# A change to a kernel

A Trainium2 kernel in Tile for eight cores. Each change is traced through the code before it is run; then its result is given, and at the end why.

## The inputs

From the reference program:

~~~python
kernel_name = 'mk_seq_preln_d2_jaxref_r8_6f1332'
~~~

The reference program's inputs, by name, type and shape, before any split over the cores:

~~~text
L0_attn_x: bfloat16 [16, 256, 128]
L0_attn_w_qkv: bfloat16 [384, 128]
L0_attn_w_o: bfloat16 [128, 128]
L0_ffn_wf: bfloat16 [128, 128]
L0_ffn_uf: bfloat16 [128, 128]
L0_ffn_bf: bfloat16 [128]
L0_ffn_wi: bfloat16 [128, 128]
L0_ffn_ui: bfloat16 [128, 128]
L0_ffn_bi: bfloat16 [128]
L0_ffn_wc: bfloat16 [128, 128]
L0_ffn_uc: bfloat16 [128, 128]
L0_ffn_bc: bfloat16 [128]
L0_ffn_wo: bfloat16 [128, 128]
L0_ffn_uo: bfloat16 [128, 128]
L0_ffn_bo: bfloat16 [128]
L0_ffn_in_c: bfloat16 [128]
L1_attn_Wq: bfloat16 [128, 128]
L1_attn_Wk: bfloat16 [128, 128]
L1_attn_Wv: bfloat16 [128, 128]
L1_attn_Wo: bfloat16 [128, 128]
L1_ffn_gate_w: bfloat16 [64, 128]
L1_ffn_gate_bias: bfloat16 [64]
L1_ffn_We_gate: bfloat16 [64, 128, 64]
L1_ffn_We_up: bfloat16 [64, 128, 64]
L1_ffn_We_down: bfloat16 [64, 64, 128]
L1_ffn_Ws_gate: bfloat16 [128, 64]
L1_ffn_Ws_up: bfloat16 [128, 64]
L1_ffn_Ws_down: bfloat16 [64, 128]
~~~

## The kernel

This version passes the check below. Parts that the changes do not touch are left out, as marked.

~~~python
import numpy as np
import concourse.bass as bass
from concourse import mybir
from concourse.masks import make_identity
F32, BF, FP = mybir.dt.float32, mybir.dt.bfloat16, mybir.dt.float16
AF, ALU, AX = mybir.ActivationFunctionType, mybir.AluOpType, mybir.AxisListType
GROUPS = [list(range(8))]
EPS = 1e-5
def input_shard_spec():
    return {}
def _positions():
    eps = float(np.finfo(np.float32).eps)
    idx = np.arange(256, dtype=np.float32)
    scale = (1.0 / (10000.0 ** (np.arange(0, 8, 2, dtype=np.float32) / 8) + eps)).astype(np.float32)
    ang = (idx[:, None] * scale[None, :]).astype(np.float32)
    pos = np.stack([np.sin(ang), np.cos(ang)], axis=-1).reshape(256, 8)
    return np.ascontiguousarray(np.tile(pos.T, (16, 1))).astype(np.float32)
def kernel(tc, ins, outs):
    nc = tc.nc
    out = outs[0]
    mm = nc.tensor.matmul
    with (
# ... lines 23 to 26 left out
    ):
        def psS(name):
            return pp.tile([128, 2, 512], F32, name=name, tag="S", bufs=3)
        def psM(shape, dt, name):
            return pp.tile(shape, dt, name=name, tag="M", bufs=2)
        def after(dma, inst, why):
            tc.add_manual_dep(
                dma.ins, inst.ins.name,
                mybir.DependencyInfo(mybir.DependencyClass.Sync, mybir.DependencyReason.DATA), reason=why,
            )
        with tc.manual_schedule(engines={mybir.EngineType.PE, mybir.EngineType.Activation, mybir.EngineType.DVE}):
            x = ins["L0_attn_x"]
            raw = cp.tile([128, 10, 128], BF, name="raw")
            W = {n: i for i, n in enumerate(("wv", "wo0", "wi", "wf", "wc", "ui", "uf", "uc", "wo", "uo"))}
# ... lines 41 to 43 left out
            xo = cp.tile([128, 4, 128], BF, name="xo")
            xs = cp.tile([128, 4, 128], BF, name="xs")
# ... lines 46 to 51 left out
            rows = cp.tile([1, 4, 128], BF, name="rows")
            for i, k in enumerate(("bi", "bf", "bc")):
                nc.sync.dma_start(out=rows[:, i, :], in_=ins["L0_ffn_" + k][:].unsqueeze(0))
            inc = cp.tile([128, 1], BF, name="inc")
# ... lines 56 to 58 left out
            gwr = cp.tile([64, 128], BF, name="gwr")
            nc.sync.dma_start(out=gwr[:], in_=ins["L1_ffn_gate_w"][:, :])
            nc.sync.dma_start(out=rows[:, 3, :], in_=ins["L0_ffn_bo"][:].unsqueeze(0))
            sqkvo = cp.tile([128, 4, 128], BF, name="sqkvo")
            for i, k in enumerate(("Wq", "Wk", "Wv", "Wo")):
                nc.sync.dma_start(out=sqkvo[:, i, :], in_=ins["L1_attn_" + k][:, :])
            gbias = cp.tile([128, 64], BF, name="gbias")
            nc.sync.dma_start(out=gbias[:], in_=ins["L1_ffn_gate_bias"][:].unsqueeze(0).broadcast_to([128, 64]))
            wsg = cp.tile([128, 2, 64], BF, name="wsg")
            nc.sync.dma_start(out=wsg[:, 0, :], in_=ins["L1_ffn_Ws_gate"][:, :])
            nc.sync.dma_start(out=wsg[:, 1, :], in_=ins["L1_ffn_Ws_up"][:, :])
            wsd = cp.tile([64, 128], BF, name="wsd")
            nc.sync.dma_start(out=wsd[:], in_=ins["L1_ffn_Ws_down"][:, :])
            epst = cp.tile([128, 1], F32, name="epst")
            nc.vector.memset(epst[:], EPS)
            warm = cp.tile([128, 2], F32, name="warm")
            nc.scalar.activation(warm[:, 0:1], epst[:], AF.Sqrt)
            idf = cp.tile([128, 128], F32, name="idf")
# ... lines 77 to 79 left out
            mhalf = cp.tile([128, 4], F32, name="mhalf")
            nc.gpsimd.memset(mhalf[:], -0.5)
            idb = cp.tile([128, 128], BF, name="idb")
            idh = cp.tile([128, 128], FP, name="idh")
            nc.vector.tensor_copy(idb[:], idf[:])
            nc.vector.tensor_copy(idh[:], idf[:])
            onesr = cp.tile([1, 128], BF, name="onesr")
            nc.vector.memset(onesr[:], 1.0)
            wT = {}
            def evac(n, src, scale, eng, dt=BF):
                t = cp.tile([128, 128], dt, name="T_" + n)
                if eng == "v":
                    nc.vector.tensor_scalar(out=t[:], in0=src, scalar1=float(scale), scalar2=None, op0=ALU.mult)
                else:
                    nc.scalar.activation(t[:], src, AF.Copy, scale=float(scale))
                wT[n] = t
            def rstd(rs, mv, sl, name):
                n = sl.stop - sl.start
                ve = wp.tile([128, n], F32, name="ve_" + name)
                nc.gpsimd.tensor_scalar(out=ve[:], in0=mv[:, sl, 1], scalar1=EPS, scalar2=1.0, op0=ALU.add, op1=ALU.mult)
                nc.gpsimd.tensor_tensor(rs[:, sl], ve[:], mhalf[:, 0:n], op=ALU.pow)
            def stat(mv, i, src, name):
                st = wp.tile([128, 6], F32, name=name)
                nc.vector.bn_stats(out=st[:], in_=src)
                nc.vector.bn_aggr(out=mv[:, i, :], in_=st[:])
            def center(dst, src, mv, rs, i):
                nc.vector.tensor_scalar(
                    out=dst, in0=src, scalar1=mv[:, i, 0:1], scalar2=rs[:, i : i + 1], op0=ALU.subtract, op1=ALU.mult
                )
            wvs = wp.tile([128, 6], F32, name="wvs")
            wvm = wp.tile([128, 2], F32, name="wvm")
            nc.vector.bn_stats(out=wvs[:], in_=raw[:, 0, :])
            nc.vector.bn_aggr(out=wvm[:], in_=wvs[:])
            wvc = wp.tile([128, 128], FP, name="wvc")
            nc.vector.tensor_scalar(out=wvc[:], in0=raw[:, 0, :], scalar1=wvm[:, 0:1], scalar2=None, op0=ALU.subtract)
            mv1 = wp.tile([128, 4, 2], F32, name="mv1")
            R = wp.tile([128, 4], FP, name="R")
            sd1 = wp.tile([128, 4], F32, name="sd1")
            for i in range(4):
                stat(mv1, i, xo[:, i, :], f"ln1_{i}")
            nc.scalar.activation(sd1[:], mv1[:, :, 1], AF.Sqrt, bias=epst[:])
            nc.scalar.activation(warm[:, 1:2], epst[:], AF.Tanh)
            with nc.allow_low_precision("fp16 token weights"):
                nc.vector.reciprocal(R[:], sd1[:])
            stA = psS("stA")
# ... lines 125 to 128 left out
            def tpraw(*names):
                for n in names:
                    nc.tensor.transpose(tpw[:, W[n] - 1, :], raw[:, W[n], :], idb[:])
            tpraw("wo0")
            evac("wo0", tpw[:, 0, :], 1.0, "a")
            mm(Mp, wvc[:], wT["wo0"][:], start=True, stop=True, skip_group_check=True)
# ... lines 135 to 139 left out
            umine = wp.tile([128, 2], FP, name="umine")
            nc.vector.tensor_copy(umine[:], gp)
            vall = wp.tile([128, 8, 2], FP, name="vall")
# ... lines 143 to 146 left out
            for j in range(4):
                mm(x1s[:, j, :], idh[:], xs[:, j, :], start=(j == 0), stop=False, skip_group_check=True)
# ... lines 149 to 153 left out
            brow = cp.tile([1, 3, 128], BF, name="brow")
            nc.vector.tensor_scalar(out=brow[:, 0:2, :], in0=rows[:, 0:2, :], scalar1=0.5, scalar2=None, op0=ALU.mult)
            nc.vector.tensor_copy(brow[:, 2, :], rows[:, 2, :])
            st = lp.tile([128, 4, 32], F32, name="st", tag="st")
            pv = lp.tile([128, 2, 32], FP, name="pv", tag="pv")
# ... lines 159 to 162 left out
            for k, s in (("ui", 0.125), ("uf", 0.125), ("uc", 0.25)):
                evac(k + "w", tpw[:, W[k] - 1, :], s, "a")
            vt = wp.tile([128, 4, 4, 32], FP, name="vt")
            vallf = vall[:].rearrange("p r b -> p (r b)")
            mv2 = wp.tile([128, 4, 2], F32, name="mv2")
            rs2 = wp.tile([128, 4], F32, name="rs2")
            xn2 = wp.tile([128, 4, 128], FP, name="xn2")
            xT2p = psM([128, 4, 128], FP, "xT2p")
            xT2 = wp.tile([128, 4, 128], FP, name="xT2")
            G = [psS("G0"), psS("G1")]
            def gview(j):
                return G[j // 2][:, j % 2, :].rearrange("p (t s c) -> p t s c", t=4, s=4)
            for j in range(4):
                for s in range(3):
                    mm(gview(j)[:, :, s, :], brow[:, s, :], onesr[:], start=(s == 0), stop=False, skip_group_check=True)
            vtc = []
            def f_vt(j):
                vtc.append(nc.vector.tensor_copy(vt[:, j, :, :], vallf[:, 4 * j : 4 * j + 4].unsqueeze(2).broadcast_to([128, 4, 32])))
                mm(x1s[:, j, :], vt[:, j, :, :].rearrange("p t s -> p (t s)"), wT["M"][:], start=False, stop=True, skip_group_check=True)
            def f_stat(j):
                stat(mv2, j, x1s[:, j, :], f"ln2_{j}")
                rstd(rs2, mv2, slice(j, j + 1), f"2{j}")
            def f_xn(j):
                center(xn2[:, j, :], x1s[:, j, :], mv2, rs2, j)
                nc.tensor.transpose(xT2p[:, j, :], xn2[:, j, :], idh[:])
                nc.scalar.copy(xT2[:, j, :], xT2p[:, j, :])
            def f_G(j):
                for s, n in enumerate(("wi", "wf", "wc")):
                    mm(gview(j)[:, :, s, :], wT[n][:], xT2[:, j, :], start=False, stop=(s == 2), skip_group_check=True)
            f_vt(0)
            f_stat(0)
            f_xn(0)
            f_G(0)
            wg = cp.tile([128, 64, 64], BF, name="wg")
            wu = cp.tile([128, 64, 64], BF, name="wu")
            wd = cp.tile([128, 16, 2, 128], BF, name="wd")
# ... lines 199 to 205 left out
            pos32 = cp.tile([128, 256], F32, name="pos32")
            kmask = cp.tile([128, 4], F32, name="kmask")
# ... lines 208 to 212 left out
            posT = cp.tile([128, 256], FP, name="posT")
            nc.gpsimd.tensor_copy(posT[:], pos32[:])
            tri = cp.tile([128, 128], BF, name="tri")
# ... lines 216 to 219 left out
            va = wp.tile([128, 2, 2, 16, 9], BF, name="va")
            nc.gpsimd.memset(va[:], 1.0)
            gwT = cp.tile([128, 64], F32, name="gwT")
            x1 = wp.tile([128, 4, 128], F32, name="x1")
            mv2o = wp.tile([128, 4, 2], F32, name="mv2o")
            rs2o = wp.tile([128, 4], F32, name="rs2o")
            xn2o = wp.tile([128, 4, 128], FP, name="xn2o")
            xT2o = wp.tile([128, 4, 128], FP, name="xT2o")
            own = {}
            def f_w1():
                t = own["tpw2"] = psM([128, 4, 128], BF, "tpw2")
                nc.tensor.transpose(t[:, 0, :], raw[:, W["wo"], :], idb[:])
                nc.tensor.transpose(t[:, 1, :], raw[:, W["uo"], :], idb[:])
                nc.tensor.transpose(t[:, 2, 0:64], gwr[:], idb[0:64, 0:64])
                evac("wo", t[:, 0, :], 1.0, "a")
                evac("uov", t[:, 1, :], 0.5, "a")
            def f_w2():
                t = own["tpw2"]
                evac("uow", t[:, 1, :], 0.25, "a")
                nc.scalar.copy(gwT[:], t[:, 2, 0:64])
            def f_x1(i):
                if i == 0:
                    own["x1p"] = psM([128, 4, 128], F32, "x1p")
                t = own["x1p"]
                mm(t[:, i, :], idh[:], xo[:, i, :], start=(i == 0), stop=False, skip_group_check=True)
                mm(t[:, i, :], umine[:, i // 2 : i // 2 + 1].broadcast_to([128, 128]), wT["M"][:], start=False, stop=True, skip_group_check=True)
                nc.scalar.copy(x1[:, i, :], t[:, i, :])
            def f_ostat(i):
                stat(mv2o, i, x1[:, i, :], f"ln2o_{i}")
                if i % 2:
                    rstd(rs2o, mv2o, slice(i - 1, i + 1), f"2o{i}")
            def f_oxn(i):
                if i == 0:
                    own["xT"] = psM([128, 4, 128], FP, "xT2op")
                    own["hp"] = psS("hp")
                center(xn2o[:, i, :], x1[:, i, :], mv2o, rs2o, i)
                nc.tensor.transpose(own["xT"][:, i, :], xn2o[:, i, :], idh[:])
                nc.scalar.copy(xT2o[:, i, :], own["xT"][:, i, :])
            def hv(i):
                return own["hp"][:, i // 2, 128 * (i % 2) : 128 * (i % 2) + 128]
            def f_hp(i):
                mm(hv(i), xT2o[:, i, :], wT["wo"][:], start=(i % 2 == 0), stop=False, skip_group_check=True)
                mm(hv(i), onesr[:], rows[:, 3, :], start=False, stop=False, skip_group_check=True)
            fill = {
                0: [lambda: f_vt(1)],
                1: [lambda: f_stat(1), lambda: f_vt(2)],
                2: [lambda: f_xn(1), lambda: f_vt(3)],
                3: [lambda: f_G(1), lambda: f_stat(2), f_w1],
                4: [lambda: f_xn(2), f_w2],
                5: [lambda: f_G(2), lambda: f_stat(3)],
                6: [lambda: f_xn(3), lambda: f_x1(0)],
                7: [lambda: f_G(3), lambda: f_x1(1), lambda: f_ostat(0)],
                8: [lambda: f_x1(2), lambda: f_ostat(1)],
                9: [lambda: f_x1(3), lambda: f_ostat(2)],
                10: [lambda: f_oxn(0)],
                11: [lambda: f_ostat(3), lambda: f_hp(0)],
                12: [lambda: f_oxn(1)],
                13: [lambda: f_oxn(2), lambda: f_hp(1)],
                14: [lambda: f_oxn(3), lambda: f_hp(2)],
            }
            for t in range(16):
# ... lines 281 to 285 left out
                nc.scalar.activation(st[:, 0:3, :], gv[:, 0:3, :], AF.Tanh)
                pv = lp.tile([128, 2, 32], FP, name="pv", tag="pv")
# ... lines 288 to 290 left out
                if t < 15:
                    st = lp.tile([128, 4, 32], F32, name="st", tag="st")
# ... lines 293 to 295 left out
                for f in fill.get(t, ()):
                    f()
            cT = wp.tile([128, 2, 8, 32], FP, name="cT")
# ... lines 299 to 304 left out
            x2 = wp.tile([128, 4, 128], F32, name="x2")
            h = wp.tile([128, 4, 128], F32, name="h")
            mv3 = wp.tile([128, 4, 2], F32, name="mv3")
            rs3 = wp.tile([128, 4], F32, name="rs3")
            xn3 = wp.tile([128, 4, 128], FP, name="xn3")
            xT3 = wp.tile([128, 2, 256], FP, name="xT3")
            qT = wp.tile([128, 2, 256], FP, name="qT")
            kM = wp.tile([128, 2, 4, 256], FP, name="kM")
            tp3, PQ = {}, {}
            def A_h(b):
                for i in (2 * b, 2 * b + 1):
                    for v, n in enumerate(("uov", "uow")):
                        mm(hv(i), cTf[:, v, i % 2 : 256 : 2], wT[n][:], start=False, stop=(v == 1), skip_group_check=True)
                return nc.scalar.activation(
                    h[:, 2 * b : 2 * b + 2, :].rearrange("p a d -> p (a d)"), own["hp"][:, b, 0:256], AF.Tanh
                )
            def A_x2(b):
                s2 = slice(2 * b, 2 * b + 2)
                nc.vector.tensor_add(x2[:, s2, :], x1[:, s2, :], h[:, s2, :])
                for i in (2 * b, 2 * b + 1):
                    stat(mv3, i, x2[:, i, :], f"ln3_{i}")
                rstd(rs3, mv3, s2, f"3{b}")
            def A_pos(b):
                PQ[b] = psS(f"pq{b}")
                for w in (1, 0):
                    mm(PQ[b][:, 0, 256 * w : 256 * w + 256], idh[:], posT[:], start=(w == 1), stop=False, skip_group_check=True)
            def A_xn(b, eng):
                tp3[b] = psM([128, 2, 128], FP, f"tp3{b}")
                for q in range(2):
                    i = 2 * b + q
                    center(xn3[:, i, :], x2[:, i, :], mv3, rs3, i)
                    nc.tensor.transpose(tp3[b][:, q, :], xn3[:, i, :], idh[:])
                dst = xT3[:, b, :].rearrange("c (p i) -> c i p", i=2)
                if eng == "a":
                    nc.scalar.copy(dst, tp3[b][:])
                else:
                    nc.vector.tensor_copy(dst, tp3[b][:])
            def A_qk(b):
                for w in (1, 0):
                    mm(PQ[b][:, 0, 256 * w : 256 * w + 256], sqkvo[:, w, :], xT3[:, b, :], start=False, stop=True, skip_group_check=True)
                for q in range(2):
                    mm(PQ[b][:, 1, 128 * q : 128 * q + 128], xT3[:, b, 128 * q : 128 * q + 128], sqkvo[:, 2, :], start=True, stop=True, skip_group_check=True)
            def A_q(b):
                nc.vector.tensor_copy(qT[:, b, :], PQ[b][:, 0, 0:256])
            def A_k(b, j, eng):
                if eng == "a":
                    nc.scalar.activation(kM[:, b, j, :], PQ[b][:, 0, 256:512], AF.Copy, scale=kmask[:, j : j + 1])
                else:
                    nc.vector.tensor_scalar(
                        out=kM[:, b, j, :], in0=PQ[b][:, 0, 256:512], scalar1=kmask[:, j : j + 1], scalar2=None, op0=ALU.mult
                    )
            def A_v(b, eng):
                src = PQ[b][:, 1, 0:256].rearrange("p (q h d) -> p q h d", q=2, h=16)
                if eng == "a":
                    nc.scalar.copy(va[:, b, :, :, 0:8], src)
                else:
                    nc.vector.tensor_copy(va[:, b, :, :, 0:8], src)
            units = [(b, j, gpair) for b in range(2) for j in range(4) for gpair in range(2)]
            S, P, O = {}, {}, {}
            def B_s(u):
                b, j, gpair = units[u]
                S[u] = psS(f"S{u}")
                for c in range(2):
                    for a in range(2):
                        r = slice(32 * (2 * gpair + a), 32 * (2 * gpair + a) + 32)
                        cols, q0 = (slice(0, 256), 0) if c == 0 else (slice(256, 384), 128)
                        mm(S[u][:, a, cols], kM[r, b, j, 128 * c : 128 * c + 128], qT[r, b, q0:], start=True, stop=True)
            def B_e(u):
                P[u] = lp.tile([128, 2, 384], BF, name="P", tag="P", bufs=6)
                nc.scalar.activation(P[u][:], S[u][:, :, 0:384], AF.Exp, scale=float(128.0**-0.5))
                for a in range(2):
                    dg = P[u][:, a, :].rearrange("p (c q) -> p c q", c=3)[:, 0:3:2, :]
                    if a:
                        nc.gpsimd.affine_select(
                            out=dg, in_=dg, pattern=[[0, 2], [1, 128]], compare_op=ALU.is_ge, fill=0.0, base=0,
                            channel_multiplier=-1,
                        )
                    else:
                        nc.vector.tensor_tensor(dg, dg, tri[:].unsqueeze(1).broadcast_to([128, 2, 128]), op=ALU.min)
            def B_o(u):
                b, j, gpair = units[u]
                if b not in O:
                    O[b] = psM([128, 2, 16, 9], F32, f"O{b}")
                o = O[b]
                for a in range(2):
                    hh = 4 * (2 * gpair + a) + j
                    mm(o[:, 0, hh, :], P[u][:, a, 0:128], va[:, b, 0, hh, :], start=True, stop=True, skip_group_check=True)
                    mm(o[:, 1, hh, :], P[u][:, a, 128:256], va[:, b, 0, hh, :], start=True, stop=False, skip_group_check=True)
                    mm(o[:, 1, hh, :], P[u][:, a, 256:384], va[:, b, 1, hh, :], start=False, stop=True, skip_group_check=True)
            x3 = wp.tile([128, 4, 128], F32, name="x3")
            mv4 = wp.tile([128, 4, 2], F32, name="mv4")
            rs4 = wp.tile([128, 4], F32, name="rs4")
            xn4 = wp.tile([128, 4, 128], F32, name="xn4")
            xT4 = wp.tile([128, 4, 128], BF, name="xT4")
            xT4f = wp.tile([128, 4, 128], F32, name="xT4f")
            cwd = [nc.dram_tensor(f"cwd{b}", [64, 256], BF) for b in range(2)]
            cwb = [cp.tile([128, 16, 256], BF, name=f"cwb{b}") for b in range(2)]
            def post(b):
                s2 = slice(2 * b, 2 * b + 2)
                rec = wp.tile([128, 2, 16], F32, name=f"rec{b}")
                nc.vector.reciprocal(rec[:], O[b][:, :, :, 8])
                on = wp.tile([128, 2, 128], FP, name=f"on{b}")
# ... lines 407 to 415 left out
                onT = wp.tile([128, 256], FP, name=f"onT{b}")
# ... lines 417 to 423 left out
                for i in (2 * b, 2 * b + 1):
                    stat(mv4, i, x3[:, i, :], f"ln4_{i}")
# ... lines 426 to 439 left out
                th = wp.tile([128, 2, 64], F32, name=f"th{b}")
                nc.scalar.activation(th[:], lg[:], AF.Tanh, scale=0.5)
                yield
                sc = wp.tile([128, 2, 64], F32, name=f"sc{b}")
                nc.vector.tensor_scalar(out=sc[:], in0=th[:], scalar1=0.5, scalar2=0.5, op0=ALU.mult, op1=ALU.add)
                sb = wp.tile([128, 2, 64], F32, name=f"sb{b}")
                nc.vector.tensor_add(sb[:], sc[:], gbias[:].unsqueeze(1).broadcast_to([128, 2, 64]))
                yield
                m8 = wp.tile([128, 16, 8], F32, name=f"m8{b}")
# ... lines 449 to 454 left out
                gs = wp.tile([128, 2, 8], F32, name=f"gs{b}")
                nc.vector.tensor_add(gs[:].rearrange("p q g -> p (q g)"), m8[:, :, 0], m8[:, :, 1])
                g8 = wp.tile([128, 2, 8], F32, name=f"g8{b}")
                pen = wp.tile([128, 2, 8], F32, name=f"pen{b}")
# ... lines 459 to 465 left out
                mk = wp.tile([128, 2, 64], F32, name=f"mk{b}")
# ... lines 467 to 473 left out
                t8 = wp.tile([128, 2, 8], F32, name=f"t8{b}")
                mr = wp.tile([128, 2, 64], F32, name=f"mr{b}")
                wsel = wp.tile([128, 2, 64], F32, name=f"wsel{b}")
                ssum = wp.tile([128, 2], F32, name=f"ssum{b}")
# ... lines 478 to 487 left out
                rsum = wp.tile([128, 2], F32, name=f"rsum{b}")
# ... lines 489 to 491 left out
                cw = wp.tile([128, 2, 64], BF, name=f"cw{b}")
# ... lines 493 to 499 left out
                cwT = wp.tile([64, 256], BF, name=f"cwT{b}")
# ... lines 501 to 503 left out
                for e in range(4):
                    nc.sync.dma_start(
                        out=cwb[b][32 * e : 32 * e + 32, :, :], in_=src[e, :, :].unsqueeze(0).broadcast_to([32, 16, 256])
                    )
            def step(g, n=1):
                for _ in range(n):
                    next(g, None)
            A_pos(0)
            A_pos(1)
            after(
# ... lines 514 to 517 left out
                A_h(0), "after the second exchange",
            )
            A_h(1)
            A_x2(0)
            A_x2(1)
            A_xn(0, "a")
# ... lines 524 to 527 left out
            B_e(0)
            A_k(0, 1, "v")
            A_v(0, "v")
            A_xn(1, "v")
            A_k(0, 2, "v")
            A_k(0, 3, "v")
            B_s(1)
            B_s(2)
            A_qk(1)
            p0 = post(0)
            todo = {1: [lambda: A_q(1), lambda: A_k(1, 0, "v")], 2: [lambda: A_k(1, 1, "v"), lambda: A_v(1, "v")],
                    3: [lambda: A_k(1, 2, "v")], 4: [lambda: A_k(1, 3, "v")]}
            for u in range(1, 16):
                B_e(u)
                for f in todo.get(u, ()):
                    f()
                if u + 2 < 16:
                    B_s(u + 2)
                B_o(u - 1)
                if u >= 9:
                    step(p0, 3)
# ... lines 549 to 551 left out
            oall = [cp.tile([128, 8, 256], BF, name=f"oall{b}") for b in range(2)]
            T, T2, y = {}, {}, {}
            def xf(b):
                return xT4[:, 2 * b : 2 * b + 2, :].rearrange("p a t -> p (a t)")
            def shared(b):
                y[b] = psM([128, 2, 128], F32, f"y{b}")
                GU = psS(f"GUs{b}")
                mm(GU[0:64, 0, 0:256], wsg[:, 0, :], xf(b), start=True, stop=True)
                mm(GU[0:64, 1, 0:256], wsg[:, 1, :], xf(b), start=True, stop=True)
                Ss = wp.tile([64, 256], BF, name=f"Ss{b}")
                nc.scalar.activation(Ss[:], GU[0:64, 0, 0:256], AF.Silu)
                Ts = wp.tile([64, 256], BF, name=f"Ts{b}")
                nc.vector.tensor_mul(Ts[:], GU[0:64, 1, 0:256], Ss[:])
                for q in range(2):
                    mm(y[b][:, q, :], Ts[:, q * 128 : q * 128 + 128], wsd[:], start=(q == 0), stop=False, skip_group_check=True)
            def C_up(n):
                b, i = divmod(n, 16)
                GU = psS(f"GU{n}")
                for w, bank in ((wg, 0), (wu, 1)):
                    wq = w[:, 4 * i : 4 * i + 4, :].rearrange("p e f -> p (e f)")
                    for k in range(2):
                        mm(GU[:, bank, 256 * k : 256 * k + 256], wq[:, k:256:2], xf(b), start=True, stop=True)
                Sg = lp.tile([128, 512], BF, name="Sg", tag="Sg", bufs=4)
                nc.scalar.activation(Sg[:], GU[:, 0, :], AF.Silu)
                T[n] = lp.tile([128, 2, 256], BF, name="T", tag="T", bufs=17)
                Tf = T[n][:].rearrange("p k t -> p (k t)")
                if n % 2 == 0:
                    U = lp.tile([128, 512], BF, name="U", tag="U", bufs=4)
                    nc.scalar.copy(U[:], GU[:, 1, :])
                    nc.vector.tensor_mul(Tf, U[:], Sg[:])
                else:
                    nc.vector.tensor_mul(Tf, GU[:, 1, :], Sg[:])
            def C_w(n):
                b, i = divmod(n, 16)
                T2[n] = lp.tile([128, 2, 256], BF, name="T2", tag="T2", bufs=8)
                eng = nc.gpsimd if n % 5 in (0, 2, 4) and n < 29 else nc.vector
                eng.tensor_mul(T2[n][:], T[n][:], cwb[b][:, i, :].unsqueeze(1).broadcast_to([128, 2, 256]))
            def C_down(n):
                b, i = divmod(n, 16)
                for k in range(2):
                    for q in range(2):
                        mm(y[b][:, q, :], T2[n][:, k, q * 128 : q * 128 + 128], wd[:, i, k, :], start=False, stop=(i == 15 and k == 1), skip_group_check=True)
            def store(b):
                om = wp.tile([128, 2, 128], BF, name=f"om{b}")
                nc.vector.tensor_add(om[:], y[b][:], x3[:, 2 * b : 2 * b + 2, :])
                with tc.collective(replica_groups=GROUPS, shared_outs=[oall[b][:]], sems=1) as cc:
                    (rs_,) = cc.sems
                    cc.remote_dma_broadcast_einops(oall[b][:], om[:].rearrange("p q d -> p (q d)"), remote_sem=rs_, repeat="R p f -> S p R f")
                    cc.wait_inc(rs_, 16, acquire=[oall[b][:]])
                nc.sync.dma_start(
                    out=out[:, :, :].rearrange("(r b) (p i) d -> b p r (i d)", b=2, i=2)[b], in_=oall[b][:]
                )
# ... lines 604 to 606 left out
            for n in range(32):
# ... lines 608 to 614 left out
                wt = 0 if n < 6 else min(32, n - 1, -(-(n - 5) * 30 // 24))
                dt = max(0, wt - 2)
# ... lines 617 to 632 left out
~~~

## The check

Each version is built for the chip and then run in the instruction-level simulator with its race detector on. The run must end, and the outputs must be finite and agree with the reference within bounds. A version can fail by a data race, a semaphore race, a deadlock, NaN or inf, wrong values, a read of memory that it has not written, or a refusal by the build. The simulator fills memory that was never written with NaN and refuses most reads of bytes that still belong to an earlier tile. Tile gives a tile its slot at its first write; tiles of one tag take their slots in the order in which the code first writes them, while other ready work may be reordered; a deadlock over slots is found when the kernel is built.

## Change 1, to the kernel above

~~~diff
--- before.py
+++ after.py
@@ -25,8 +25,9 @@
         tc.sbuf_pool(name="loop", bufs=3) as lp,
         tc.psum_pool(name="psum", bufs=1) as pp,
     ):
-        def psS(name):
-            return pp.tile([128, 2, 512], F32, name=name, tag="S", bufs=3)
+        big = pp.tile([128, 6, 512], F32, name="big")
+        def slot(k):
+            return big[:, 2 * (k % 3) : 2 * (k % 3) + 2, :]
         def psM(shape, dt, name):
             return pp.tile(shape, dt, name=name, tag="M", bufs=2)
         def after(dma, inst, why):
@@ -106,22 +107,7 @@
                 nc.vector.tensor_scalar(
                     out=dst, in0=src, scalar1=mv[:, i, 0:1], scalar2=rs[:, i : i + 1], op0=ALU.subtract, op1=ALU.mult
                 )
-            wvs = wp.tile([128, 6], F32, name="wvs")
-            wvm = wp.tile([128, 2], F32, name="wvm")
-            nc.vector.bn_stats(out=wvs[:], in_=raw[:, 0, :])
-            nc.vector.bn_aggr(out=wvm[:], in_=wvs[:])
-            wvc = wp.tile([128, 128], FP, name="wvc")
-            nc.vector.tensor_scalar(out=wvc[:], in0=raw[:, 0, :], scalar1=wvm[:, 0:1], scalar2=None, op0=ALU.subtract)
-            mv1 = wp.tile([128, 4, 2], F32, name="mv1")
-            R = wp.tile([128, 4], FP, name="R")
-            sd1 = wp.tile([128, 4], F32, name="sd1")
-            for i in range(4):
-                stat(mv1, i, xo[:, i, :], f"ln1_{i}")
-            nc.scalar.activation(sd1[:], mv1[:, :, 1], AF.Sqrt, bias=epst[:])
-            nc.scalar.activation(warm[:, 1:2], epst[:], AF.Tanh)
-            with nc.allow_low_precision("fp16 token weights"):
-                nc.vector.reciprocal(R[:], sd1[:])
-            stA = psS("stA")
+            stA = slot(2)
             x1s = stA[:, 0, :].rearrange("p (j d) -> p j d", j=4)
             gp = stA[:, 1, 0:2]
             Mp = stA[:, 1, 128:256]
@@ -129,8 +115,26 @@
             def tpraw(*names):
                 for n in names:
                     nc.tensor.transpose(tpw[:, W[n] - 1, :], raw[:, W[n], :], idb[:])
+            wvs = wp.tile([128, 6], F32, name="wvs")
+            wvm = wp.tile([128, 2], F32, name="wvm")
+            wvc = wp.tile([128, 128], FP, name="wvc")
+            mv1 = wp.tile([128, 4, 2], F32, name="mv1")
+            st1 = wp.tile([128, 4, 6], F32, name="st1")
+            R = wp.tile([128, 4], FP, name="R")
+            sd1 = wp.tile([128, 4], F32, name="sd1")
             tpraw("wo0")
             evac("wo0", tpw[:, 0, :], 1.0, "a")
+            nc.vector.bn_stats(out=wvs[:], in_=raw[:, 0, :])
+            nc.vector.bn_stats(out=st1[:, 0, :], in_=xo[:, 0, :])
+            nc.vector.bn_aggr(out=wvm[:], in_=wvs[:])
+            for i in range(1, 4):
+                nc.vector.bn_stats(out=st1[:, i, :], in_=xo[:, i, :])
+            for i in range(4):
+                nc.vector.bn_aggr(out=mv1[:, i, :], in_=st1[:, i, :])
+            nc.scalar.activation(sd1[:], mv1[:, :, 1], AF.Sqrt, bias=epst[:])
+            nc.vector.tensor_scalar(out=wvc[:], in0=raw[:, 0, :], scalar1=wvm[:, 0:1], scalar2=None, op0=ALU.subtract)
+            with nc.allow_low_precision("fp16 token weights"):
+                nc.vector.reciprocal(R[:], sd1[:])
             mm(Mp, wvc[:], wT["wo0"][:], start=True, stop=True, skip_group_check=True)
             evac("M", Mp, 1.0, "a", FP)
             for b in range(2):
@@ -144,8 +148,6 @@
                 (rs_,) = cc.sems
                 cc.remote_dma_broadcast_einops(vall[:], umine[:], remote_sem=rs_, repeat="R p f -> S p R f")
                 cc.wait_inc(rs_, 16, acquire=[vall[:]])
-            for j in range(4):
-                mm(x1s[:, j, :], idh[:], xs[:, j, :], start=(j == 0), stop=False, skip_group_check=True)
             tpraw("wi", "wf", "wc", "ui", "uf", "uc")
             for k, s in (("wi", 0.5), ("wf", 0.5), ("wc", 1.0)):
                 evac(k, tpw[:, W[k] - 1, :], s, "a")
@@ -160,39 +162,65 @@
                 out=st[:, 3, :], in0=inc[:].broadcast_to([128, 32]), scalar1=2.0, scalar2=None, op0=ALU.mult
             )
             nc.vector.tensor_copy(pv[:, 0, :], st[:, 3, :])
-            for k, s in (("ui", 0.125), ("uf", 0.125), ("uc", 0.25)):
-                evac(k + "w", tpw[:, W[k] - 1, :], s, "a")
             vt = wp.tile([128, 4, 4, 32], FP, name="vt")
             vallf = vall[:].rearrange("p r b -> p (r b)")
             mv2 = wp.tile([128, 4, 2], F32, name="mv2")
+            st2 = wp.tile([128, 4, 6], F32, name="st2")
+            sd2 = wp.tile([128, 2], F32, name="sd2")
             rs2 = wp.tile([128, 4], F32, name="rs2")
             xn2 = wp.tile([128, 4, 128], FP, name="xn2")
             xT2p = psM([128, 4, 128], FP, "xT2p")
             xT2 = wp.tile([128, 4, 128], FP, name="xT2")
-            G = [psS("G0"), psS("G1")]
+            G = [slot(0), slot(1)]
             def gview(j):
                 return G[j // 2][:, j % 2, :].rearrange("p (t s c) -> p t s c", t=4, s=4)
-            for j in range(4):
+            for j in range(2):
                 for s in range(3):
                     mm(gview(j)[:, :, s, :], brow[:, s, :], onesr[:], start=(s == 0), stop=False, skip_group_check=True)
+                mm(x1s[:, j, :], idh[:], xs[:, j, :], start=(j == 0), stop=False, skip_group_check=True)
             vtc = []
             def f_vt(j):
                 vtc.append(nc.vector.tensor_copy(vt[:, j, :, :], vallf[:, 4 * j : 4 * j + 4].unsqueeze(2).broadcast_to([128, 4, 32])))
+            def f_x1s(j):
                 mm(x1s[:, j, :], vt[:, j, :, :].rearrange("p t s -> p (t s)"), wT["M"][:], start=False, stop=True, skip_group_check=True)
-            def f_stat(j):
-                stat(mv2, j, x1s[:, j, :], f"ln2_{j}")
-                rstd(rs2, mv2, slice(j, j + 1), f"2{j}")
+            def f_bn(j):
+                nc.vector.bn_stats(out=st2[:, j, :], in_=x1s[:, j, :])
+            def f_ag(j):
+                nc.vector.bn_aggr(out=mv2[:, j, :], in_=st2[:, j, :])
             def f_xn(j):
                 center(xn2[:, j, :], x1s[:, j, :], mv2, rs2, j)
+            def f_tp(j):
                 nc.tensor.transpose(xT2p[:, j, :], xn2[:, j, :], idh[:])
-                nc.scalar.copy(xT2[:, j, :], xT2p[:, j, :])
+            def f_ev(j, eng):
+                if eng == "a":
+                    nc.scalar.copy(xT2[:, j, :], xT2p[:, j, :])
+                else:
+                    nc.vector.tensor_copy(xT2[:, j, :], xT2p[:, j, :])
             def f_G(j):
                 for s, n in enumerate(("wi", "wf", "wc")):
                     mm(gview(j)[:, :, s, :], wT[n][:], xT2[:, j, :], start=False, stop=(s == 2), skip_group_check=True)
-            f_vt(0)
-            f_stat(0)
+            def f_pre(j):
+                for s in range(3):
+                    mm(gview(j)[:, :, s, :], brow[:, s, :], onesr[:], start=(s == 0), stop=False, skip_group_check=True)
+                mm(x1s[:, j, :], idh[:], xs[:, j, :], start=False, stop=False, skip_group_check=True)
+            for j in range(2):
+                f_vt(j)
+                f_x1s(j)
+            f_bn(0)
+            f_bn(1)
+            f_ag(0)
+            f_ag(1)
+            nc.scalar.activation(sd2[:], mv2[:, 0:2, 1], AF.Sqrt, bias=epst[:])
+            nc.scalar.activation(warm[:, 1:2], epst[:], AF.Tanh)
+            nc.vector.reciprocal(rs2[:, 0:2], sd2[:])
             f_xn(0)
+            f_tp(0)
+            f_xn(1)
+            f_ev(0, "v")
             f_G(0)
+            f_tp(1)
+            for k, s in (("ui", 0.125), ("uf", 0.125), ("uc", 0.25)):
+                evac(k + "w", tpw[:, W[k] - 1, :], s, "a")
             wg = cp.tile([128, 64, 64], BF, name="wg")
             wu = cp.tile([128, 64, 64], BF, name="wu")
             wd = cp.tile([128, 16, 2, 128], BF, name="wd")
@@ -226,64 +254,74 @@
             xn2o = wp.tile([128, 4, 128], FP, name="xn2o")
             xT2o = wp.tile([128, 4, 128], FP, name="xT2o")
             own = {}
-            def f_w1():
+            st2o = wp.tile([128, 4, 6], F32, name="st2o")
+            def w_tp():
                 t = own["tpw2"] = psM([128, 4, 128], BF, "tpw2")
                 nc.tensor.transpose(t[:, 0, :], raw[:, W["wo"], :], idb[:])
                 nc.tensor.transpose(t[:, 1, :], raw[:, W["uo"], :], idb[:])
                 nc.tensor.transpose(t[:, 2, 0:64], gwr[:], idb[0:64, 0:64])
-                evac("wo", t[:, 0, :], 1.0, "a")
-                evac("uov", t[:, 1, :], 0.5, "a")
-            def f_w2():
-                t = own["tpw2"]
-                evac("uow", t[:, 1, :], 0.25, "a")
-                nc.scalar.copy(gwT[:], t[:, 2, 0:64])
-            def f_x1(i):
+            def w_ev1():
+                evac("wo", own["tpw2"][:, 0, :], 1.0, "a")
+                evac("uov", own["tpw2"][:, 1, :], 0.5, "a")
+            def w_ev2():
+                evac("uow", own["tpw2"][:, 1, :], 0.25, "a")
+                nc.scalar.copy(gwT[:], own["tpw2"][:, 2, 0:64])
+            def o_x1(i):
                 if i == 0:
                     own["x1p"] = psM([128, 4, 128], F32, "x1p")
                 t = own["x1p"]
                 mm(t[:, i, :], idh[:], xo[:, i, :], start=(i == 0), stop=False, skip_group_check=True)
                 mm(t[:, i, :], umine[:, i // 2 : i // 2 + 1].broadcast_to([128, 128]), wT["M"][:], start=False, stop=True, skip_group_check=True)
-                nc.scalar.copy(x1[:, i, :], t[:, i, :])
-            def f_ostat(i):
-                stat(mv2o, i, x1[:, i, :], f"ln2o_{i}")
+            def o_cp(i):
+                nc.scalar.copy(x1[:, i, :], own["x1p"][:, i, :])
+            def o_bn(i):
+                nc.vector.bn_stats(out=st2o[:, i, :], in_=own["x1p"][:, i, :])
+            def o_ag(i):
+                nc.vector.bn_aggr(out=mv2o[:, i, :], in_=st2o[:, i, :])
                 if i % 2:
                     rstd(rs2o, mv2o, slice(i - 1, i + 1), f"2o{i}")
-            def f_oxn(i):
+            def o_xn(i):
+                center(xn2o[:, i, :], x1[:, i, :], mv2o, rs2o, i)
+            def o_tp(i):
                 if i == 0:
                     own["xT"] = psM([128, 4, 128], FP, "xT2op")
-                    own["hp"] = psS("hp")
-                center(xn2o[:, i, :], x1[:, i, :], mv2o, rs2o, i)
                 nc.tensor.transpose(own["xT"][:, i, :], xn2o[:, i, :], idh[:])
+            def o_ev(i):
                 nc.scalar.copy(xT2o[:, i, :], own["xT"][:, i, :])
             def hv(i):
-                return own["hp"][:, i // 2, 128 * (i % 2) : 128 * (i % 2) + 128]
+                return slot(2)[:, i // 2, 128 * (i % 2) : 128 * (i % 2) + 128]
             def f_hp(i):
                 mm(hv(i), xT2o[:, i, :], wT["wo"][:], start=(i % 2 == 0), stop=False, skip_group_check=True)
                 mm(hv(i), onesr[:], rows[:, 3, :], start=False, stop=False, skip_group_check=True)
-            fill = {
-                0: [lambda: f_vt(1)],
-                1: [lambda: f_stat(1), lambda: f_vt(2)],
-                2: [lambda: f_xn(1), lambda: f_vt(3)],
-                3: [lambda: f_G(1), lambda: f_stat(2), f_w1],
-                4: [lambda: f_xn(2), f_w2],
-                5: [lambda: f_G(2), lambda: f_stat(3)],
-                6: [lambda: f_xn(3), lambda: f_x1(0)],
-                7: [lambda: f_G(3), lambda: f_x1(1), lambda: f_ostat(0)],
-                8: [lambda: f_x1(2), lambda: f_ostat(1)],
-                9: [lambda: f_x1(3), lambda: f_ostat(2)],
-                10: [lambda: f_oxn(0)],
-                11: [lambda: f_ostat(3), lambda: f_hp(0)],
-                12: [lambda: f_oxn(1)],
-                13: [lambda: f_oxn(2), lambda: f_hp(1)],
-                14: [lambda: f_oxn(3), lambda: f_hp(2)],
+            PF = {
+                0: [(f_G, 1), (f_pre, 2)], 1: [(f_x1s, 2), (f_pre, 3)], 2: [(f_x1s, 3)], 3: [(w_tp,)], 5: [(f_tp, 2), (o_x1, 0)],
+                6: [(f_G, 2), (f_tp, 3), (o_x1, 1)], 7: [(f_G, 3), (o_x1, 2)], 8: [(o_x1, 3)],
+                12: [(o_tp, 0)], 13: [(o_tp, 1), (f_hp, 0)], 14: [(o_tp, 2), (f_hp, 1)], 15: [(o_tp, 3), (f_hp, 2)],
             }
+            AFl = {
+                3: [(w_ev1,)], 4: [(w_ev2,)], 5: [(f_ev, 2, "a"), (o_cp, 0)], 6: [(f_ev, 3, "a"), (o_cp, 1)], 7: [(o_cp, 2)], 8: [(o_cp, 3)],
+                12: [(o_ev, 0)], 13: [(o_ev, 1)], 14: [(o_ev, 2)], 15: [(o_ev, 3)],
+            }
+            DF = {
+                -1: [(f_ev, 1, "v"), (f_vt, 2), (f_vt, 3)], 1: [(f_bn, 2)], 2: [(f_ag, 2), (f_bn, 3)], 3: [(f_ag, 3)],
+                4: [(f_xn, 2)], 5: [(f_xn, 3)], 6: [(o_bn, 0), (o_bn, 1)], 7: [(o_ag, 0), (o_ag, 1)], 8: [(o_bn, 2), (o_bn, 3)],
+                9: [(o_ag, 2), (o_ag, 3)], 10: [(o_xn, 0)], 11: [(o_xn, 1)], 12: [(o_xn, 2)], 13: [(o_xn, 3)],
+            }
+            def run(table, t):
+                for f, *a in table.get(t, ()):
+                    f(*a)
+                    if f is f_ag:
+                        rstd(rs2, mv2, slice(a[0], a[0] + 1), f"2{a[0]}")
+            run(DF, -1)
             for t in range(16):
                 gv = gview(t // 4)[:, t % 4, :, :]
                 for s, n in enumerate(("ui", "uf", "uc")):
                     mm(gv[:, s, :], wT[n + "v"][:], pv[:, 0, :], start=False, stop=(t == 0), skip_group_check=True)
                     if t:
                         mm(gv[:, s, :], wT[n + "w"][:], pv[:, 1, :], start=False, stop=True, skip_group_check=True)
+                run(PF, t)
                 nc.scalar.activation(st[:, 0:3, :], gv[:, 0:3, :], AF.Tanh)
+                run(AFl, t)
                 pv = lp.tile([128, 2, 32], FP, name="pv", tag="pv")
                 nc.vector.scalar_tensor_tensor(
                     out=pv[:], in0=st[:, 0:2, :], scalar=1.0, in1=st[:, 2:4, :], op0=ALU.add, op1=ALU.mult
@@ -293,8 +331,7 @@
                     nc.vector.scalar_tensor_tensor(
                         out=st[:, 3, :], in0=pv[:, 1, :], scalar=0.5, in1=pv[:, 0, :], op0=ALU.mult, op1=ALU.add
                     )
-                for f in fill.get(t, ()):
-                    f()
+                run(DF, t)
             cT = wp.tile([128, 2, 8, 32], FP, name="cT")
             with tc.collective(replica_groups=GROUPS, shared_outs=[cT[:]], sems=1) as cc:
                 (rs_,) = cc.sems
@@ -311,29 +348,34 @@
             qT = wp.tile([128, 2, 256], FP, name="qT")
             kM = wp.tile([128, 2, 4, 256], FP, name="kM")
             tp3, PQ = {}, {}
-            def A_h(b):
-                for i in (2 * b, 2 * b + 1):
-                    for v, n in enumerate(("uov", "uow")):
-                        mm(hv(i), cTf[:, v, i % 2 : 256 : 2], wT[n][:], start=False, stop=(v == 1), skip_group_check=True)
-                return nc.scalar.activation(
-                    h[:, 2 * b : 2 * b + 2, :].rearrange("p a d -> p (a d)"), own["hp"][:, b, 0:256], AF.Tanh
-                )
-            def A_x2(b):
-                s2 = slice(2 * b, 2 * b + 2)
-                nc.vector.tensor_add(x2[:, s2, :], x1[:, s2, :], h[:, s2, :])
-                for i in (2 * b, 2 * b + 1):
-                    stat(mv3, i, x2[:, i, :], f"ln3_{i}")
-                rstd(rs3, mv3, s2, f"3{b}")
+            st3 = wp.tile([128, 4, 6], F32, name="st3")
+            def A_hp(i):
+                for v, n in enumerate(("uov", "uow")):
+                    mm(hv(i), cTf[:, v, i % 2 : 256 : 2], wT[n][:], start=False, stop=(v == 1), skip_group_check=True)
+            def A_h(i):
+                return nc.scalar.activation(h[:, i, :], hv(i), AF.Tanh)
+            def A_x2(i):
+                nc.vector.tensor_add(x2[:, i, :], x1[:, i, :], h[:, i, :])
+            def A_bn(i):
+                nc.vector.bn_stats(out=st3[:, i, :], in_=x2[:, i, :])
+            def A_ag(i):
+                nc.vector.bn_aggr(out=mv3[:, i, :], in_=st3[:, i, :])
+                if i % 2:
+                    rstd(rs3, mv3, slice(i - 1, i + 1), f"3{i}")
             def A_pos(b):
-                PQ[b] = psS(f"pq{b}")
+                if b == 0:
+                    PQ[b] = (slot(0)[:, 0, :], slot(0)[:, 1, 0:256].rearrange("p (q d) -> p q d", q=2))
+                else:
+                    PQ[b] = (psM([128, 512], F32, "pq1"), slot(0)[:, :, 384:512])
                 for w in (1, 0):
-                    mm(PQ[b][:, 0, 256 * w : 256 * w + 256], idh[:], posT[:], start=(w == 1), stop=False, skip_group_check=True)
-            def A_xn(b, eng):
-                tp3[b] = psM([128, 2, 128], FP, f"tp3{b}")
-                for q in range(2):
-                    i = 2 * b + q
-                    center(xn3[:, i, :], x2[:, i, :], mv3, rs3, i)
-                    nc.tensor.transpose(tp3[b][:, q, :], xn3[:, i, :], idh[:])
+                    mm(PQ[b][0][:, 256 * w : 256 * w + 256], idh[:], posT[:], start=(w == 1), stop=False, skip_group_check=True)
+            def A_xn(i):
+                if i % 2 == 0:
+                    tp3[i // 2] = psM([128, 2, 128], FP, f"tp3{i}")
+                center(xn3[:, i, :], x2[:, i, :], mv3, rs3, i)
+            def A_tp(i):
+                nc.tensor.transpose(tp3[i // 2][:, i % 2, :], xn3[:, i, :], idh[:])
+            def A_xT(b, eng):
                 dst = xT3[:, b, :].rearrange("c (p i) -> c i p", i=2)
                 if eng == "a":
                     nc.scalar.copy(dst, tp3[b][:])
@@ -341,20 +383,21 @@
                     nc.vector.tensor_copy(dst, tp3[b][:])
             def A_qk(b):
                 for w in (1, 0):
-                    mm(PQ[b][:, 0, 256 * w : 256 * w + 256], sqkvo[:, w, :], xT3[:, b, :], start=False, stop=True, skip_group_check=True)
-                for q in range(2):
-                    mm(PQ[b][:, 1, 128 * q : 128 * q + 128], xT3[:, b, 128 * q : 128 * q + 128], sqkvo[:, 2, :], start=True, stop=True, skip_group_check=True)
+                    mm(PQ[b][0][:, 256 * w : 256 * w + 256], sqkvo[:, w, :], xT3[:, b, :], start=False, stop=True, skip_group_check=True)
+            def A_vv(b):
+                for q in range(2):
+                    mm(PQ[b][1][:, q, :], xT3[:, b, 128 * q : 128 * q + 128], sqkvo[:, 2, :], start=True, stop=True, skip_group_check=True)
             def A_q(b):
-                nc.vector.tensor_copy(qT[:, b, :], PQ[b][:, 0, 0:256])
+                nc.vector.tensor_copy(qT[:, b, :], PQ[b][0][:, 0:256])
             def A_k(b, j, eng):
                 if eng == "a":
-                    nc.scalar.activation(kM[:, b, j, :], PQ[b][:, 0, 256:512], AF.Copy, scale=kmask[:, j : j + 1])
+                    nc.scalar.activation(kM[:, b, j, :], PQ[b][0][:, 256:512], AF.Copy, scale=kmask[:, j : j + 1])
                 else:
                     nc.vector.tensor_scalar(
-                        out=kM[:, b, j, :], in0=PQ[b][:, 0, 256:512], scalar1=kmask[:, j : j + 1], scalar2=None, op0=ALU.mult
+                        out=kM[:, b, j, :], in0=PQ[b][0][:, 256:512], scalar1=kmask[:, j : j + 1], scalar2=None, op0=ALU.mult
                     )
             def A_v(b, eng):
-                src = PQ[b][:, 1, 0:256].rearrange("p (q h d) -> p q h d", q=2, h=16)
+                src = PQ[b][1].rearrange("p q (h d) -> p q h d", h=16)
                 if eng == "a":
                     nc.scalar.copy(va[:, b, :, :, 0:8], src)
                 else:
@@ -363,7 +406,7 @@
             S, P, O = {}, {}, {}
             def B_s(u):
                 b, j, gpair = units[u]
-                S[u] = psS(f"S{u}")
+                S[u] = slot(u + 1)
                 for c in range(2):
                     for a in range(2):
                         r = slice(32 * (2 * gpair + a), 32 * (2 * gpair + a) + 32)
@@ -421,8 +464,11 @@
                     mm(ao[:, q, :], onT[:, q:256:2], sqkvo[:, 3, :], start=True, stop=True)
                 nc.vector.tensor_add(x3[:, s2, :], ao[:], x2[:, s2, :])
                 yield
-                for i in (2 * b, 2 * b + 1):
-                    stat(mv4, i, x3[:, i, :], f"ln4_{i}")
+                st4 = wp.tile([128, 2, 6], F32, name=f"st4{b}")
+                for q in range(2):
+                    nc.vector.bn_stats(out=st4[:, q, :], in_=x3[:, 2 * b + q, :])
+                for q in range(2):
+                    nc.vector.bn_aggr(out=mv4[:, 2 * b + q, :], in_=st4[:, q, :])
                 rstd(rs4, mv4, s2, f"4{b}")
                 yield
                 tq = psM([128, 2, 128], F32, f"tp4{b}")
@@ -509,43 +555,61 @@
                 for _ in range(n):
                     next(g, None)
             A_pos(0)
-            A_pos(1)
+            for i in range(4):
+                A_hp(i)
+            h0 = A_h(0)
             after(
                 nc.sync.dma_start(
                     out=wd[:].rearrange("p q s h -> p q (s h)"),
                     in_=ins["L1_ffn_We_down"][:, :, :].rearrange("(q e) (f s) h -> (e f) q (s h)", e=4, s=2),
                 ),
-                A_h(0), "after the second exchange",
+                h0, "after the second exchange",
             )
-            A_h(1)
+            for i in range(1, 4):
+                A_h(i)
             A_x2(0)
             A_x2(1)
-            A_xn(0, "a")
+            A_bn(0)
+            A_bn(1)
+            A_ag(0)
+            A_ag(1)
+            A_x2(2)
+            A_x2(3)
+            A_bn(2)
+            A_bn(3)
+            A_ag(2)
+            A_ag(3)
+            for i in range(2):
+                A_xn(i)
+                A_tp(i)
+            A_xT(0, "a")
             A_qk(0)
             A_k(0, 0, "a")
             A_q(0)
             B_s(0)
-            B_e(0)
+            B_s(1)
+            A_vv(0)
             A_k(0, 1, "v")
             A_v(0, "v")
-            A_xn(1, "v")
             A_k(0, 2, "v")
             A_k(0, 3, "v")
-            B_s(1)
-            B_s(2)
-            A_qk(1)
+            PF = {0: [(A_tp, 2), (A_tp, 3), (A_pos, 1)], 2: [(A_qk, 1)], 4: [(A_vv, 1)]}
+            DF = {
+                -1: [(A_xn, 2), (A_xn, 3)], 1: [(A_xT, 1, "v")], 2: [(A_q, 1)], 3: [(A_k, 1, 0, "v")], 4: [(A_k, 1, 1, "v")],
+                5: [(A_k, 1, 2, "v")], 6: [(A_k, 1, 3, "v")], 7: [(A_v, 1, "v")],
+            }
             p0 = post(0)
-            todo = {1: [lambda: A_q(1), lambda: A_k(1, 0, "v")], 2: [lambda: A_k(1, 1, "v"), lambda: A_v(1, "v")],
-                    3: [lambda: A_k(1, 2, "v")], 4: [lambda: A_k(1, 3, "v")]}
-            for u in range(1, 16):
+            run(DF, -1)
+            for u in range(16):
                 B_e(u)
-                for f in todo.get(u, ()):
-                    f()
                 if u + 2 < 16:
                     B_s(u + 2)
-                B_o(u - 1)
-                if u >= 9:
-                    step(p0, 3)
+                run(PF, u)
+                run(DF, u)
+                if u:
+                    B_o(u - 1)
+                if u >= 8:
+                    step(p0, 1)
             B_o(15)
             for _ in p0:
                 pass
@@ -555,7 +619,7 @@
                 return xT4[:, 2 * b : 2 * b + 2, :].rearrange("p a t -> p (a t)")
             def shared(b):
                 y[b] = psM([128, 2, 128], F32, f"y{b}")
-                GU = psS(f"GUs{b}")
+                GU = slot(2 + 17 * b)
                 mm(GU[0:64, 0, 0:256], wsg[:, 0, :], xf(b), start=True, stop=True)
                 mm(GU[0:64, 1, 0:256], wsg[:, 1, :], xf(b), start=True, stop=True)
                 Ss = wp.tile([64, 256], BF, name=f"Ss{b}")
@@ -566,7 +630,7 @@
                     mm(y[b][:, q, :], Ts[:, q * 128 : q * 128 + 128], wsd[:], start=(q == 0), stop=False, skip_group_check=True)
             def C_up(n):
                 b, i = divmod(n, 16)
-                GU = psS(f"GU{n}")
+                GU = slot(3 + n + n // 16)
                 for w, bank in ((wg, 0), (wu, 1)):
                     wq = w[:, 4 * i : 4 * i + 4, :].rearrange("p e f -> p (e f)")
                     for k in range(2):
@@ -612,8 +676,8 @@
                         pass
                 if n == 15:
                     shared(1)
-                wt = 0 if n < 6 else min(32, n - 1, -(-(n - 5) * 30 // 24))
-                dt = max(0, wt - 2)
+                wt = 0 if n < 7 else min(32, n - 1, -(-(n - 6) * 30 // 24))
+                dt = max(0, wt - 4)
                 while nw < wt:
                     C_w(nw)
                     nw += 1
~~~

### Trace

1. The hunks in order.
 - `psS` (tag "S", three slots of two banks) becomes one PSUM tile `big` [128,6,512], with `slot(k)` as a view of banks 2(k%3) and 2(k%3)+1.
 - The LN1 statistics move behind `tpraw("wo0")`; `stA = slot(2)`.
 - The x1s seed matmuls move; G is slots 0 and 1.
 - Tokens 0 and 1 take sqrt plus reciprocal; tokens 2 and 3 are prepared in the loop.
 - `fill` becomes tables PF, AFl and DF. hp is slot(2).
 - LN3 is split; PQ[0] sits in slot 0. PQ[1] is an M tile plus columns 384:512 of slot 0.
 - S[u] is slot(u+1); the attention loop starts at u=0.
 - `post` batches its bn_stats and steps once from u=8.
 - GU takes slots by number; `wt` and `dt` change.

2. Space. `big` is 6*512*4 = 12288 bytes, six banks. Tag M has two buffers of one bank each, eight banks in all, as before. `psM([128, 512], F32, "pq1")` is 2048 bytes, exactly one bank. SBUF changes little: a few short st tiles take the place of those that `stat` made.

3. Accumulation bits in bank 4 (x1s). Can a later start wipe an open sum? `start=(j == 0)` occurs once, then x1s(1) is seeded with start=False onto clear bits and overwrites. `f_pre(2)` and `f_pre(3)` also have start=False; their columns were not written since the clear, so they overwrite, and f_x1s(2), f_x1s(3) add. The Mp and gp sums are in bank 5. The Trainium skill's PSUM page says first_mm clears the whole bank's bits on the written quadrants, and no other start reaches bank 4 until `f_hp(0)` at t=13. The last x1s read is f_xn(3) at t=5. Closed.

4. Bits in G. gview(0..3) are banks 0,1,2,3. Each gets one start (s==0), then s=1,2 on clear bits. gview(2) is seeded in PF[0], completed by f_G(2) at t=6 and first read at t=8; gview(3) gets f_G(3) at t=7 and is read at t=12. f_G(1) comes at t=0, for t=4. All in time.

5. Producers for the tables. f_vt(2), f_vt(3) run in DF[-1], and f_x1s(2) at t=1, f_x1s(3) at t=2. f_bn(2) is at DF[1], f_bn(3) at DF[2], f_ag at 2 and 3, with rs2 made by `if f is f_ag:`. Then f_xn(2) DF[4], f_tp(2) PF[5], f_ev ACT 5, f_G(2) PF[6]; token 3 is one trip later. rs2 columns 0 and 1 come from `nc.vector.reciprocal(rs2[:, 0:2], sd2[:])`. Every read has an earlier writer.
 Own tokens: o_x1(0..3) at t=5,6,7,8; o_bn(0),(1) at 6, (2),(3) at 8; o_ag at 7 and 9; o_xn at 10..13; o_tp at 12..15; f_hp(0..2) at 13..15. f_hp(3) lies in left-out lines, if those are unchanged, after o_ev(3).

6. Does the order on PE, ACT and DVE make a cycle over tag M? First writes: tpw, xT2p, tpw2, x1p, xT2op, tp30, tp32, pq1, O0.
 - tpw2 (t=3) needs tpw, last read by the "w" evacs before the loop.
 - x1p (t=5) cannot use xT2p's slot, live until f_ev(3) at t=6. It takes tpw2's slot, freed by w_ev2 at ACT t=4. That is before t=5.
 - xT2op (t=12) takes xT2p's. tp30 takes x1p's, freed at t=8.
 - tp32 (PF[0] of attention) takes xT2op's, freed by o_ev(3) at ACT 15. pq1 takes tp30's, freed by A_xT(0).
 - O0's first write is B_o(0) at u=1; it needs tp32, freed by A_xT(1,"v") in DF[1]. `run(DF, u)` stands above `B_o(u - 1)`, and A_xT(1) needs only A_tp(2), A_tp(3) from u=0. No cycle.
 - O1 at u=9 can use pq1's slot, last read by A_k(1,3) at DF[6], or O0's after `post` has read it. `post` is partly left out; its visible PSUM tiles are consumed in sequence, with one slot beside O1.

7. Slot 0 in attention. PQ[0] holds q and k in bank 0 and v in bank 1, 0:256. B_s(2) = slot(3) = slot 0 at u=0 overwrites columns 0:384. A_q, A_k(0,0..3) and A_v(0) all stand before the loop, so the overlap is a tracked write after read. A_pos(0)'s bank 0 had its last G read at t=3.
 A_vv(0) starts in bank 1, while q and k accumulate in bank 0; no clear crosses.

8. Does V of b=1 survive? A_vv(1) at u=4 writes slot(0)[:, :, 384:512]; S5 (written at u=3) and S8 (u=6) use only 0:384 of these banks. A start clears bits, not data, so S8 leaves V intact for A_v(1) at u=7. S5's data likewise survives A_vv(1)'s start, since each score matmul is complete in itself. V is consumed first by B_o(8) at u=9.

9. Bank collisions there. A_vv(1) is PE, exp(5) ACT, A_v(1) DVE, in the same banks, with exp(5) at columns disjoint from those of the other two. All are one tile, and Tile serializes any same-bank pair of two engines within a tensor, so reads against reads are ordered too.
 Across row tiles queue order alone is not enough: B_s(u) and B_s(u+3) use other row groups in one bank, but exp(u) must read between them. Within one S, a=0 and a=1 go to separate banks. B_s(5) followed by A_vv(1) is a 32-row tile followed by a contraction over all 128 rows; A_vv uses every row group, so it is not another row tile of the same mode. A_vv(0) before B_s(2) has A_v(0) between. The row-tile hazard does not arise.

10. Score operands. B_s(0), B_s(1) use j=0 from A_k(0,0); B_s(2) uses j=1. B_s(8) at u=6 needs qT and kM(1,0), from DF[2] and DF[3]; B_s(10) at u=8 needs DF[4]; B_s(14) at u=12 needs DF[6]. A_qk(1) at u=2 needs A_xT(1) at DF[1] and A_pos(1) at u=0. Good.

11. hp: f_hp(0) starts bank 4, f_hp(2) bank 5; hv(1) and hv(3) land on clear bits. A_hp adds; A_h(0..3) read before B_s(1) takes slot 2. PE reuse waits on those reads.

12. MoE slots. shared(0) slot 2; C_up(0) slot 0, C_up(15) slot 18%3=0, shared(1) 19%3=1, C_up(16) 20%3=2, C_up(31) 35%3=2. Overlaps are tracked by bank anyway.

13. Counts. wt: n=6 gives 0, n=7 gives 2, n=20 gives 18, n=31 gives 30. Live T is at most 8 of 17. T2: wt-dt = 4, plus up to 2 new before C_down, 6 of 8; after n=31, 26..31 is 6 even if all C_w precede the downs. The tail is left out. No slot deadlock follows.

14. Operand rules. New DVE reads of x1p and xT2p have one PSUM input each; GpSimd gets only SBUF through rstd; sd2 and rs2 are F32. `vtc[0]` exists for the left-out DMA lines. The new names (AFl, PF, DF) do not shadow AF or FP in use.

15. Weighing: no fault was found. The riskiest access is A_vv(1) in the spare columns of score banks, closed by S ending at column 384 and by same-bank ordering inside `big`. The remaining doubt is left-out code that might depend on order. The forecast is a pass.

Verdict before the run: it passes the check (chance of passing: 82 in 100).

### Result

The version passed the check.

## Why change 1 passed

A near version deadlocked:

~~~text
concourse.bass_interp.DeadlockException: Deadlock detected!
Tile v1_716 (needed by I-717, InstMatmult from kernel.py::391) is waiting for a slot of tag 'M' of pool 'psum' (bufs=2); all of that tag's slots are held by O0_669, pq1_657.
If the tiles on a line above must be live at the same time, raise bufs= for their tag or give some of them another tag.
Core 0, ins I-718, InstMatmult from kernel.py::391 deadlocked waiting for instruction I-717, InstMatmult from kernel.py::391 to start in instruction I-718
Core 0, ins I-720, InstMatmult from kernel.py::436 deadlocked waiting for instruction I-718, InstMatmult from kernel.py::391 to start in instruction I-720
[cut]
~~~

From that version to this one:

~~~diff
--- before.py
+++ after.py
@@ -365,7 +365,7 @@
             def A_pos(b):
                 if b == 0:
-                    PQ[b] = (slot(0)[:, 0, :], slot(0)[:, 1, :])
+                    PQ[b] = (slot(0)[:, 0, :], slot(0)[:, 1, 0:256].rearrange("p (q d) -> p q d", q=2))
                 else:
-                    PQ[b] = (psM([128, 512], F32, "pq1"), None)
+                    PQ[b] = (psM([128, 512], F32, "pq1"), slot(0)[:, :, 384:512])
                 for w in (1, 0):
                     mm(PQ[b][0][:, 256 * w : 256 * w + 256], idh[:], posT[:], start=(w == 1), stop=False, skip_group_check=True)
@@ -386,8 +386,6 @@
                     mm(PQ[b][0][:, 256 * w : 256 * w + 256], sqkvo[:, w, :], xT3[:, b, :], start=False, stop=True, skip_group_check=True)
             def A_vv(b):
-                if b:
-                    PQ[b] = (PQ[b][0], psM([128, 256], F32, "v1"))
-                for q in range(2):
-                    mm(PQ[b][1][:, 128 * q : 128 * q + 128], xT3[:, b, 128 * q : 128 * q + 128], sqkvo[:, 2, :], start=True, stop=True, skip_group_check=True)
+                for q in range(2):
+                    mm(PQ[b][1][:, q, :], xT3[:, b, 128 * q : 128 * q + 128], sqkvo[:, 2, :], start=True, stop=True, skip_group_check=True)
             def A_q(b):
                 nc.vector.tensor_copy(qT[:, b, :], PQ[b][0][:, 0:256])
@@ -400,5 +398,5 @@
                     )
             def A_v(b, eng):
-                src = PQ[b][1][:, 0:256].rearrange("p (q h d) -> p q h d", q=2, h=16)
+                src = PQ[b][1].rearrange("p q (h d) -> p q h d", h=16)
                 if eng == "a":
                     nc.scalar.copy(va[:, b, :, :, 0:8], src)
~~~

The place most likely to break is the V product of b=1. It needs PSUM while `pq1` is still being read and `O0` is already open, and tag "M" has `bufs=2`.

The near version allocated `psM([128, 256], F32, "v1")` there. Its message says tile `v1_716` waits for a slot of tag 'M' with all slots held by `O0_669, pq1_657`. In the printed order `B_o(0)` writes O0 at u=1. `A_vv(1)` comes at u=4, ahead of the last pq1 readers `A_k(1, 2)` and `A_k(1, 3)` at u=5 and 6. O0 stays until `post(0)`. The in-order PE queue stops at the v1 matmul, so the later score and `B_o` matmuls cannot follow. What closes the cycle is not shown: by the data they need alone, in the printed order, the last pq1 readers stand behind scores only up to S6, and `B_s(6)` is issued ahead of `A_vv(1)`. The lines that end with `[cut]` show only matmuls waiting on one another.

This version takes no third M tile: `slot(0)[:, :, 384:512]` puts V in columns that the scores leave free, because `B_s` writes `slice(0, 256)` and `slice(256, 384)`. S5 and S8 share those banks, but a start clears bits, not data, and each V matmul is complete in itself. `A_v(1)` at u=7 still finds V. All of it is one tile, `big`, so Tile orders same-bank accesses of two engines. The rule of two slots per tag comes from `psM` and the message.

On a chip. No chip run of this version is shown, and a pass in the simulator leaves that open.

The trace in hindsight. Steps 6 to 8 decided it: the M order, then V in columns 384:512.

Step 13 stands up to a recount. It says "T2: wt-dt = 4, plus up to 2 new before C_down, 6 of 8; after n=31, 26..31 is 6". At n=31 wt is min(32, 30, 32) = 30 and dt is 26, so the live T2 are 26 to 29, four, and with the last two, six; that part holds. Its "Live T is at most 8 of 17" holds too: wt is 0 at n=6, so at most T tiles 0 to 7, eight, are live at n=7 before that trip's `C_w` calls, and later trips hold no more than seven if each makes one `C_up`. 

Step 5 leaned on unseen lines for f_hp(3), step 6 on `post`, step 13 on the tail; the pass settles the first for the simulator only, and the slot questions of steps 6 and 13 were settled when the kernel was built.

To carry over. When a PSUM tile is moved out of a two-slot tag into spare columns of shared banks, list the tiles of that tag alive at its first write, and check that the other writers of those banks stop short of the borrowed columns.
